# A change to a kernel

A Trainium2 kernel in Tile for eight cores. Each change is traced through the code before it is run; then its result is given, and at the end why.

## The inputs

From the reference program:

~~~python
kernel_name = 'mk_flamingo_gated_d1_seqx_r8_1472a2'
~~~

The reference program's inputs, by name, type and shape, before any split over the cores:

~~~text
x: bfloat16 [4, 256, 256]
ctx_2048: bfloat16 [4, 1601, 256]
g_xattn: bfloat16 [1]
g_ffn: bfloat16 [1]
L0_xattn_Wq: bfloat16 [256, 256]
L0_xattn_bq: bfloat16 [256]
L0_xattn_Wkv: bfloat16 [256, 512]
L0_xattn_bkv: bfloat16 [512]
L0_xattn_Wp: bfloat16 [256, 256]
L0_xattn_bp: bfloat16 [256]
L0_ffn_router_w: bfloat16 [64, 256]
L0_ffn_gate_up_proj: bfloat16 [64, 128, 256]
L0_ffn_down_proj: bfloat16 [64, 256, 64]
L0_ffn_shared_gate_w: bfloat16 [64, 256]
L0_ffn_shared_up_w: bfloat16 [64, 256]
L0_ffn_shared_down_w: bfloat16 [256, 64]
L0_ffn_shared_expert_gate_w: bfloat16 [1, 256]
~~~

## The kernel

This version passes the check below. Parts that the changes do not touch are left out, as marked.

~~~python
import math
import concourse.bass as bass
import concourse.tile as tile
from concourse import mybir
f32 = mybir.dt.float32
bf16 = mybir.dt.bfloat16
f16 = mybir.dt.float16
ALU = mybir.AluOpType
ACT = mybir.ActivationFunctionType
AX = mybir.AxisListType
PSUM = bass.MemoryType.PSUM
RG = [list(range(8))]
NCH = 51
QB = 256
NQB = 4
MAGIC = 12582912.0
LN255 = math.log(255.0)
PAD = -30000.0
LEAD = 15
BETA = 0.3
FILL = 0.7
DENSITY = 0.45
WIN = 1.7
AXES = ("core_a", "core_b", "hbm")
def input_shard_spec():
    return {
        "L0_ffn_gate_up_proj": (AXES, None, None),
        "L0_ffn_down_proj": (AXES, None, None),
    }
def kernel(tc, ins, outs):
    nc = tc.nc
    ET = mybir.EngineType
    from contextlib import ExitStack
    with ExitStack() as es:
        cp = es.enter_context(tc.tile_pool(name="const", bufs=1))
        wk = es.enter_context(tc.tile_pool(name="work", bufs=2))
        pp = es.enter_context(tc.tile_pool(name="ps", bufs=1, space=PSUM))
        with tc.manual_schedule(engines={ET.PE, ET.Activation, ET.DVE, ET.Pool}):
            body(tc, nc, ins, outs, cp, wk, pp, es)
def body(tc, nc, ins, outs, cp, wk, pp, es):
    from contextlib import ExitStack
    pro = ExitStack()
    pr = pro.enter_context(tc.tile_pool(name="pro", bufs=1))
# ... lines 44 to 47 left out
    def ps2(shape=(128, 1024), dt=f32):
        return pp.tile(list(shape), dt, tag="mx", name="mx", bufs=2)
    def ps1(shape=(128, 512), dt=f32):
        return pp.tile(list(shape), dt, tag="st", name="st", bufs=3)
    def psa(shape=(128, 512), dt=f32):
        return pp.tile(list(shape), dt, tag="acc", name="acc", bufs=1)
    pid = nc.sync.partition_id()
    wqkv = pr.tile([128, 2, 768], bf16, name="wqkv")
    nc.scalar.dma_start(out=wqkv[:, :, 256:768], in_=ins["L0_xattn_Wkv"][:, :].rearrange("(k p) n -> p k n", p=128))
    bkv = pr.tile([128, 512], bf16, name="bkv")
# ... lines 58 to 60 left out
    bqb = pr.tile([128, 256], bf16, name="bqb")
    nc.scalar.dma_start(out=bqb[:], in_=ins["L0_xattn_bq"][:].unsqueeze(0).to_broadcast([128, 256]))
    xt = pr.tile([128, 256], bf16, name="xt")
    nc.sync.dma_start(out=xt[:], in_=x[bass.ds(pid * 128, 128), :])
    cxl = pr.tile([128, 7, 256], bf16, tag="c35", name="cxl", bufs=2)
# ... lines 66 to 69 left out
    gts = cp.tile([128, 2, 1], bf16, name="gts")
    nc.sync.dma_start(out=gts[:, 0, :], in_=ins["g_xattn"][:].unsqueeze(0).to_broadcast([128, 1]))
    nc.sync.dma_start(out=gts[:, 1, :], in_=ins["g_ffn"][:].unsqueeze(0).to_broadcast([128, 1]))
    gun = pr.tile([128, 8, 256], bf16, name="gun")
    nc.sync.dma_start(out=gun[:], in_=ins["L0_ffn_gate_up_proj"][:, :, :].rearrange("e n f -> n e f"))
    dn = pr.tile([128, 2, 8, 64], bf16, name="dn")
    for k in range(2):
        nc.sync.dma_start(out=dn[:, k], in_=ins["L0_ffn_down_proj"][:, k * 128:(k + 1) * 128, :].rearrange("e p i -> p e i"))
    wp = cp.tile([32, 8, 256], bf16, name="wp")
    nc.sync.dma_start(out=wp[:], in_=ins["L0_xattn_Wp"][:, :].rearrange("(r p) f -> p r f", p=32))
    bp = cp.tile([1, 256], bf16, name="bp")
    nc.sync.dma_start(out=bp[:], in_=ins["L0_xattn_bp"][:].unsqueeze(0))
    rwn = cp.tile([65, 256], bf16, name="rwn")
    nc.sync.dma_start(out=rwn[0:64, :], in_=ins["L0_ffn_router_w"][:, :])
    nc.sync.dma_start(out=rwn[64:65, :], in_=ins["L0_ffn_shared_expert_gate_w"][:, :])
    sgun = cp.tile([128, 256], bf16, name="sgun")
    nc.sync.dma_start(out=sgun[0:64, :], in_=ins["L0_ffn_shared_gate_w"][:, :])
    nc.sync.dma_start(out=sgun[64:128, :], in_=ins["L0_ffn_shared_up_w"][:, :])
    sdn = cp.tile([128, 2, 64], bf16, name="sdn")
    nc.sync.dma_start(out=sdn[:], in_=ins["L0_ffn_shared_down_w"][:, :].rearrange("(k p) i -> p k i", p=128))
    xm = cp.tile([128, NQB, 256], bf16, name="xm")
# ... lines 91 to 93 left out
    identf = cp.tile([128, 128], f32, name="identf")
    nc.gpsimd.memset(identf[:], 1.0)
    nc.gpsimd.affine_select(out=identf[:], in_=identf[:], compare_op=ALU.is_equal, fill=0.0, base=0, pattern=[[-1, 128]], channel_multiplier=1)
    identb = cp.tile([128, 128], bf16, name="identb")
    nc.gpsimd.tensor_copy(identb[:], identf[:])
    identh = cp.tile([128, 128], f16, name="identh")
    nc.gpsimd.tensor_copy(identh[:], identf[:])
    onesb = cp.tile([128, 128], bf16, name="onesb")
    nc.gpsimd.memset(onesb[:], 1.0)
    zerob = cp.tile([128, 256], bf16, name="zerob")
    nc.gpsimd.memset(zerob[:], 0.0)
    chalf = cp.tile([128, 1], f32, name="chalf")
    nc.gpsimd.memset(chalf[:], -0.5)
    cmagic = cp.tile([128, 1], f32, name="cmagic")
    nc.gpsimd.memset(cmagic[:], MAGIC)
    cnmagic = cp.tile([128, 1], f32, name="cnmagic")
    nc.gpsimd.memset(cnmagic[:], -MAGIC)
    onesf = cp.tile([1, 2], f32, name="onesf")
    nc.gpsimd.memset(onesf[:], 1.0)
    onesh = cp.tile([128, 32], f16, name="onesh")
    nc.gpsimd.memset(onesh[:], 1.0)
    c1024 = cp.tile([128, 128], f16, name="c1024")
    nc.gpsimd.memset(c1024[:], 1024.0)
    qaug = cp.tile([128, 8, 2, 4, 32], f16, name="qaug")
    kaug = pr.tile([128, 2, NCH, 32], f16, name="kaug")
    padm = cp.tile([128, 2], f32, name="padm")
    def late_constants():
        nc.gpsimd.memset(qaug[:], 0.0)
        nc.gpsimd.memset(qaug[:, :, :, :, 18:19], 1.0)
        nc.gpsimd.memset(kaug[:], 0.0)
        nc.gpsimd.memset(kaug[:, :, :, 16:18], 1.0)
        nc.gpsimd.memset(padm[:], 0.0)
        nc.gpsimd.affine_select(out=padm[:, 0:1], in_=padm[:, 0:1], compare_op=ALU.is_ge, fill=PAD, base=-1, pattern=[[0, 1]], channel_multiplier=1)
        nc.gpsimd.affine_select(out=padm[:, 1:2], in_=padm[:, 1:2], compare_op=ALU.is_ge, fill=PAD, base=-14, pattern=[[0, 1]], channel_multiplier=1)
        nc.gpsimd.affine_select(out=padm[:, 1:2], in_=padm[:, 1:2], compare_op=ALU.is_ge, fill=PAD, base=18, pattern=[[0, 1]], channel_multiplier=-1)
        for h in range(2):
            nc.gpsimd.tensor_copy(kaug[:, h, 48, 18:19], padm[:, 0:1])
            nc.gpsimd.tensor_copy(kaug[:, h, 50, 18:19], padm[:, 1:2])
    sel = cp.tile([128, 2, 18], f32, name="sel")
    sel4 = cp.tile([128, 32], bf16, name="sel4")
    selA = cp.tile([128, 2, 32], f32, name="selA")
    selS = cp.tile([128, 32], f32, name="selS")
    gmask = cp.tile([128, 4, 16], f32, name="gmask")
    corrT = cp.tile([32, 2], f32, name="corrT")
    def selectors():
        nc.gpsimd.memset(sel[:], 0.0)
        nc.gpsimd.memset(selA[:], 0.0)
        nc.gpsimd.memset(selS[:], 0.0)
        nc.gpsimd.memset(gmask[:], 0.0)
        for j in range(2):
            nc.gpsimd.memset(selS[64 + 32 * j:65 + 32 * j, :], 1.0)
        for j in range(4):
            rows = slice(32 * j, 32 * j + 32)
            for h in range(2):
                if j < 2:
                    nc.gpsimd.tensor_copy(sel[rows, h, 0:16], identf[rows, 32 * j + 16 * h:32 * j + 16 * h + 16])
                else:
                    nc.gpsimd.tensor_copy(sel[rows, h, 14 + j:15 + j], identf[rows, 32 * j:32 * j + 1])
            nc.gpsimd.tensor_copy(sel4[rows, :], identf[rows, 32 * j:32 * j + 32])
    ksend = pr.tile([128, 8, 8, 32], f16, tag="c4", name="ksend", bufs=2)
    vsend = pr.tile([128, 8, 7, 32], f32, name="vsend")
    xT = pr.tile([128, 2, 128], bf16, name="xT")
    cxT = pr.tile([128, 7, 2, 128], bf16, tag="c35", name="cxT", bufs=2)
    s6 = cp.tile([128, 6], f32, name="s6")
    mv = cp.tile([128, 2], f32, name="mv")
    ve = cp.tile([128, 1], f32, name="ve")
    rs4 = cp.tile([128, 1], f32, name="rs4")
    bq4 = pr.tile([128, 256], f32, name="bq4")
    def ctx_tr(c0, c1, eng):
        pt = ps1((128, 4, 2, 128), bf16)
        for c in range(c0, c1):
            for k in range(2):
                nc.tensor.transpose(pt[:, c - c0, k, :], cxl[:, c, k * 128:(k + 1) * 128], identb[:])
        f = nc.scalar.copy if eng == 0 else nc.vector.tensor_copy
        f(cxT[:, c0:c1], pt[:, 0:c1 - c0])
    def kv_proj(dst, c):
        nc.tensor.matmul(dst, lhsT=onesb[:], rhs=bkv[:], start=True, stop=False)
        for k in range(2):
            nc.tensor.matmul(dst, lhsT=cxT[:, c, k, :], rhs=wqkv[:, k, 256:768], start=False, stop=(k == 1))
    def quant(dst, src, g0, n):
        sh = [128, n, 16]
        sc = pr.tile(sh, f32, name=f"qs{n}", bufs=2)
        rc = pr.tile(sh, f32, name=f"qr{n}", bufs=2)
        t1 = pr.tile(sh + [16], f32, name=f"qt{n}", bufs=2)
        s4 = src.rearrange("p n (g d) -> p n g d", d=16)
        nc.vector.tensor_reduce(out=sc[:], in_=s4, axis=AX.X, op=ALU.max, apply_absolute_value=True)
        nc.vector.tensor_scalar(out=sc[:], in0=sc[:], scalar1=1.0 / 127.0, scalar2=1e-8, op0=ALU.mult, op1=ALU.max)
        nc.vector.reciprocal(rc[:], sc[:])
        nc.vector.tensor_tensor(out=t1[:], in0=s4, in1=rc[:].unsqueeze(3).to_broadcast(sh + [16]), op=ALU.mult)
        fl = t1[:].rearrange("p n g d -> p (n g d)")
        nc.scalar.activation(fl, fl, ACT.Identity, bias=cmagic[:])
        yield
        nc.vector.tensor_scalar(out=fl, in0=fl, scalar1=MAGIC - 127.0, scalar2=MAGIC + 127.0, op0=ALU.max, op1=ALU.min)
        for i in range(n):
            nc.vector.scalar_tensor_tensor(
                out=ksend[:, :, g0 + i, :].rearrange("p s (h d) -> p s h d", h=2),
                in0=t1[:, i].rearrange("p (s h) d -> p s h d", h=2), scalar=-MAGIC,
                in1=sc[:, i].rearrange("p (s h) -> p s h", h=2).unsqueeze(3).to_broadcast([128, 8, 2, 16]),
                op0=ALU.add, op1=ALU.mult)
        yield
    nc.vector.bn_stats(s6[:], xt[:])
    nc.vector.bn_aggr(mv[:], s6[:])
    nc.vector.tensor_scalar(out=ve[:], in0=mv[:, 1:2], scalar1=1e-5, scalar2=None, op0=ALU.add)
    nc.gpsimd.tensor_tensor(out=rs4[:], in0=ve[:], in1=chalf[:], op=ALU.pow)
    nc.gpsimd.tensor_scalar(out=rs4[:], in0=rs4[:], scalar1=-0.25, scalar2=0.0, op0=ALU.mult, op1=ALU.add)
    nc.gpsimd.tensor_scalar(out=bq4[:], in0=bqb[:], scalar1=0.25, scalar2=0.0, op0=ALU.mult, op1=ALU.add)
    late_constants()
    def kvpair(cs):
        t = ps2((128, 2, 512))
        for n, c in enumerate(cs):
            kv_proj(t[:, n, :], c)
        return t
    def vout(t, n, c):
        nc.scalar.copy(vsend[:, :, c, :], t[:, n, 256:512].rearrange("p (s m) -> p s m", s=8))
    pt = ps1((128, 4, 2, 128), bf16)
    for k in range(2):
        nc.tensor.transpose(pt[:, 1, k, :], xt[:, k * 128:(k + 1) * 128], identb[:])
    for k in range(2):
        nc.tensor.transpose(pt[:, 0, k, :], cxl[:, 6, k * 128:(k + 1) * 128], identb[:])
    nc.scalar.copy(xT[:], pt[:, 1])
    nc.scalar.copy(cxT[:, 6], pt[:, 0])
    ctx_tr(0, 2, 0)
    ctx_tr(2, 6, 1)
# ... lines 217 to 219 left out
    csb = pr.tile([128, 256], f32, name="csb")
    nc.scalar.copy(csb[:], pcs[:, 0:256])
    tD = ps2((128, 2, 512))
    for k in range(2):
        nc.tensor.matmul(tD[:, 1, 0:256], lhsT=xT[:, k, :], rhs=wqkv[:, k, 0:256], start=(k == 0), stop=(k == 1))
    kv_proj(tD[:, 0, :], 6)
    kq = pr.tile([128, 2, 256], f32, name="kq")
    nc.vector.scalar_tensor_tensor(out=kq[:, 1, :], in0=csb[:], scalar=mv[:, 0:1], in1=tD[:, 1, 0:256], op0=ALU.mult, op1=ALU.subtract)
    nc.vector.scalar_tensor_tensor(out=kq[:, 1, :], in0=kq[:, 1, :], scalar=rs4[:], in1=bq4[:], op0=ALU.mult, op1=ALU.add)
    nc.scalar.copy(kq[:, 0, :], tD[:, 0, 0:256])
    vout(tD, 0, 6)
    qD = quant(None, kq[:], 6, 2)
    tA = kvpair((0, 1))
    next(qD)
    qA = quant(None, tA[:, :, 0:256], 0, 2)
    next(qA)
    next(qD)
    vout(tA, 0, 0)
    vout(tA, 1, 1)
    tB = kvpair((2, 3))
    qB = quant(None, tB[:, :, 0:256], 2, 2)
    next(qB)
    next(qA)
    vout(tB, 0, 2)
    vout(tB, 1, 3)
    tC = kvpair((4, 5))
    qC = quant(None, tC[:, :, 0:256], 4, 2)
    next(qC)
    next(qB)
    next(qC)
    vout(tC, 0, 4)
    vout(tC, 1, 5)
    recvk = pr.tile([128, 8, 256], f16, tag="c4", name="recvk", bufs=2)
    recvv = pr.tile([128, 8, 224], f32, name="recvv")
    with tc.collective(replica_groups=RG, shared_outs=[recvk[:]], sems=1) as cc:
        inc = cc.remote_dma_broadcast_einops(recvk[:], ksend[:].rearrange("p s c n -> p (s c n)"), remote_sem=cc.sems[0], rearrange="R p (S t) -> S p R t")
        cc.wait_inc(cc.sems[0], inc, acquire=[recvk[:]])
    with tc.collective(replica_groups=RG, shared_outs=[recvv[:]], sems=1) as cc:
        inc = cc.remote_dma_broadcast_einops(recvv[:], vsend[:].rearrange("p s c n -> p (s c n)"), remote_sem=cc.sems[0], rearrange="R p (S t) -> S p R t")
        cc.wait_inc(cc.sems[0], inc, acquire=[recvv[:]])
    selectors()
    rk = recvk[:].rearrange("p r (c h d) -> p r c h d", c=8, h=2)
    KT = [cp.tile([128, 1920], f16, name=f"KT{h}") for h in range(2)]
    QT1 = [cp.tile([128, 1024], f16, name=f"QT1_{h}") for h in range(2)]
    QT2 = [cp.tile([128, 1024], f16, name=f"QT2_{h}") for h in range(2)]
    def k_copy(h, eng, i0, i1):
        for i in range(i0, i1):
            eng(kaug[:, h, 8 * i:8 * i + 8, 0:16], rk[:, :, i, h, :])
    def k_rest(h, eng):
        for c, r in ((48, 0), (49, 7), (50, 6)):
            eng(kaug[:, h, c, 0:16], rk[:, r, 6, h, :])
    def k_tr(h, b, eng):
        pt = ps1((128, 4, 128), f16)
        for i in range(4):
            c = (b * 4 + i) * 4
            nc.tensor.transpose(pt[:, i, :], kaug[:, h, c:c + 4, :].rearrange("p c n -> p (c n)"), identh[:])
        eng(KT[h][:, b * 512:(b + 1) * 512], pt[:].rearrange("p i n -> p (i n)"))
    def k_tr_rest(h, eng):
        pt = ps1((32, 3, 128), f16)
        for i in range(3):
            nc.tensor.transpose(pt[:, i, :], kaug[:, h, 48 + i, :], identh[:])
        eng(KT[h][0:32, 1536:1920], pt[:].rearrange("p i n -> p (i n)"))
    def q_copy(h, eng):
        for rep in range(4):
            eng(qaug[:, :, h, rep, 0:16], rk[:, :, 7, h, :])
    def qtr(dst, t, h):
        nc.tensor.transpose(dst, qaug[:, t, h, :, :].rearrange("p r c -> p (r c)"), identh[:])
    def q_tr(h, t0, n, eng):
        pt = ps1((128, 512), f16)
        for t in range(n):
            qtr(pt[:, t * 128:(t + 1) * 128], t0 + t, h)
        eng(QT1[h][:, t0 * 128:(t0 + n) * 128], pt[:, 0:n * 128])
    V, S, G = nc.vector.tensor_copy, nc.scalar.copy, nc.gpsimd.tensor_copy
    q_copy(0, V)
    k_copy(0, V, 0, 6)
    k_rest(0, S)
    q_tr(0, 0, 2, S)
    k_tr(0, 0, V)
    k_tr(0, 1, S)
    k_tr(0, 2, S)
    k_tr_rest(0, S)
    q_copy(1, S)
    k_copy(1, G, 0, 6)
    k_rest(1, G)
    pmax = cp.tile([128, 2, 8, 8], f32, name="pmax")
    nm = cp.tile([128, 2, 8], f32, name="nm")
    vi = cp.tile([128, NCH, 32], f16, name="vi")
    svb = cp.tile([128, 32], f32, name="svb")
    corr = cp.tile([128, 32], f32, name="corr")
    units = [(qb, h) for qb in range(NQB) for h in range(2)]
    def p1_steps(qb, h):
        lt = lambda j, t: QT1[h][32 * j:32 * j + 32, t * 128:(t + 1) * 128]
        kt = lambda j, a, b: KT[h][32 * j:32 * j + 32, a:b]
        def full(t, g):
            def f():
                two = ps2()
                j0, blk = 2 * (g % 2), g // 2
                for q in range(2):
                    nc.tensor.matmul(two[:, q * 512:(q + 1) * 512], lhsT=lt(j0 + q, t), rhs=kt(j0 + q, blk * 512, (blk + 1) * 512), start=True, stop=True)
                nc.vector.tensor_reduce(out=pmax[:, h, t, g:g + 1], in_=two[:], axis=AX.X, op=ALU.max)
            return f
        def rest():
            two = ps2((128, 2, 512))
            ts = slice(2 * qb, 2 * qb + 2)
            for i in range(2):
                nc.tensor.matmul(two[:, i, 0:275], lhsT=lt(0, 2 * qb + i), rhs=kt(0, 1536, 1811), start=True, stop=True)
            nc.vector.tensor_reduce(out=pmax[:, h, ts, 6], in_=two[:, :, 0:275], axis=AX.X, op=ALU.max)
            nc.vector.tensor_reduce(out=nm[:, h, ts], in_=pmax[:, h, ts, 0:7], axis=AX.X, op=ALU.max, negate=True)
            nb4 = nm[:, h, ts].unsqueeze(2).to_broadcast([128, 2, 4])
            nc.vector.tensor_scalar(out=qaug[:, ts, h, :, 16], in0=nb4, scalar1=LN255, scalar2=None, op0=ALU.add)
            nc.vector.scalar_tensor_tensor(out=qaug[:, ts, h, :, 17], in0=nb4, scalar=LN255, in1=qaug[:, ts, h, :, 16], op0=ALU.add, op1=ALU.subtract)
        return [full(2 * qb + g // 6, g % 6) for g in range(12)] + [rest]
    def qt2(qb, h):
        pt = ps1((128, 256), f16)
        for t2 in range(2):
            qtr(pt[:, t2 * 128:(t2 + 1) * 128], 2 * qb + t2, h)
        nc.scalar.copy(QT2[h][:, qb * QB:(qb + 1) * QB], pt[:])
    lo = [(((0, 2 * b), (0, 2 * b + 1)), ((1, 2 * b), (1, 2 * b + 1))) for b in range(6)]
    hi = [(((2, 2 * b), (2, 2 * b + 1)), ((3, 2 * b), (3, 2 * b + 1))) for b in range(6)]
    last = (((0, 12), (0, 13)), ((0, 14),))
    cid = lambda j, i: 4 * i + j if i < 12 else 36 + i
    accS = {}
    orecvs = {}
    ust = {}
    def st_fill(u, k, prs):
        qb, h = units[u]
        d = ust[(u, k)] = {"chunks": [cid(j, i) for pr in prs for (j, i) in pr]}
        n = len(d["chunks"]) * 256
        E = d["E"] = wk.tile([128, 1024], f16, name="E", bufs=5)
        off = 0
        dsts = []
        for pr in prs:
            dst = ps1()
            for q, (j, i) in enumerate(pr):
                nc.tensor.matmul(dst[:, q * 256:(q + 1) * 256], lhsT=KT[h][32 * j:32 * j + 32, i * 128:(i + 1) * 128], rhs=QT2[h][32 * j:32 * j + 32, qb * QB:(qb + 1) * QB], start=True, stop=True)
            m = len(pr) * 256
            nc.scalar.activation(E[:, off:off + m], dst[:, 0:m], ACT.Exp)
            off += m
        R = d["R"] = wk.tile([128, 1024], f16, name="R", bufs=4)
        nc.gpsimd.tensor_scalar(out=R[:, 0:n], in0=E[:, 0:n], scalar1=1.0, scalar2=1024.0, op0=ALU.mult, op1=ALU.add)
    def accmm(u, k):
        if u not in accS:
# ... lines 362 to 365 left out
        def av(q):
            g = q % 2
            nc.tensor.matmul(acc[32 * g:32 * g + 32, 0:256], lhsT=vi[:, d["chunks"][q], :], rhs=d["R"][:, q * 256:(q + 1) * 256], start=(k == 0 and q < 2), stop=True, skip_group_check=True)
        def sm(q):
            g = 3 if q == 3 else 2
            nc.tensor.matmul(acc[32 * g:32 * g + 32, 0:256], lhsT=onesh[:], rhs=d["E"][:, q * 256:(q + 1) * 256], start=(k == 0 and q in (0, 3)), stop=True, skip_group_check=True)
        for f, q in ((sm, 0), (av, 0), (av, 1), (sm, 1), (av, 2), (av, 3), (sm, 2), (sm, 3)):
            if q < n:
                f(q)
    def acc_out(u):
        a = wk.tile([128, 256], f32, name=f"accS{units[u][1]}", bufs=2)
        nc.scalar.copy(a[:], accS[u][0][:, 0:256])
        accS[u][1] = a
    def exchange(qb, src):
        orecv = wk.tile([32, 8, 32], bf16, name="orecv", bufs=4)
        with tc.collective(replica_groups=RG, shared_outs=[orecv[:]], sems=1) as cc:
            inc = cc.remote_dma_broadcast_einops(orecv[:], src[:], remote_sem=cc.sems[0], rearrange="R p (S t) -> S p R t")
            cc.wait_inc(cc.sems[0], inc, acquire=[orecv[:]])
        orecvs[qb] = orecv
    def finish(qb):
        po = ps1((128, 4, 18))
        for t in range(2):
            for h in range(2):
                nc.tensor.matmul(po[:, 2 * t + h, :], lhsT=accS[2 * qb + h][1][:, t * 128:(t + 1) * 128], rhs=sel[:, h, :], start=True, stop=True)
        r4 = wk.tile([128, 4, 1], f32, name="r4")
        nc.vector.tensor_reduce(out=r4[:, :, 0], in_=po[:, :, 16:18], axis=AX.X, op=ALU.add)
        nc.vector.reciprocal(r4[:], r4[:])
        nc.vector.tensor_scalar(out=r4[:], in0=r4[:], scalar1=1e-8, scalar2=None, op0=ALU.max)
        pn = wk.tile([128, 2, 32], f32, name="pn")
        pg = pn[:].rearrange("p t (h d) -> p (t h) d", h=2)
        nc.vector.tensor_tensor(out=pg.rearrange("p (t h) d -> p t h d", h=2), in0=po[:, :, 0:16].rearrange("p (t h) d -> p t h d", h=2), in1=corr[:].rearrange("p (h d) -> p h d", h=2).unsqueeze(1).to_broadcast([128, 2, 2, 16]), op=ALU.subtract)
        nc.vector.tensor_tensor(out=pg, in0=pg, in1=r4[:].to_broadcast([128, 4, 16]), op=ALU.mult)
        yield
        pt = ps1()
        for t in range(2):
            nc.tensor.transpose(pt[0:32, t * 128:(t + 1) * 128], pn[:, t, :], identf[:])
        pay = wk.tile([32, 256], bf16, name="pay", bufs=4)
        nc.scalar.copy(pay[:], pt[0:32, 0:256])
        yield
        yield
        yield
        exchange(qb, pay)
    tg = cp.tile([128, 2], f32, name="tg")
    hg = cp.tile([128, 1], f32, name="hg")
    wsend = pr.tile([128, 3072], bf16, name="wsend")
    wall = cp.tile([128, 8, 3072], bf16, name="wall")
    rwT = cp.tile([128, 2, 65], f32, name="rwT")
    sgT = cp.tile([128, 2, 128], bf16, name="sgT")
    sdT = cp.tile([64, 256], bf16, name="sdT")
    vfl = recvv[:].rearrange("p r n -> p (r n)")
    def v_scale():
        vm = cp.tile([128, 32], f32, name="vm")
        nc.vector.tensor_reduce(out=vm[:], in_=vfl.rearrange("p (c n) -> p n c", n=32), axis=AX.X, op=ALU.max, apply_absolute_value=True)
        yield
        yield
        pv = ps1()
        nc.tensor.transpose(pv[0:32, 0:128], vm[:], identf[:])
        vmx = cp.tile([32, 1], f32, name="vmx")
        nc.vector.tensor_reduce(out=vmx[:], in_=pv[0:32, 0:128], axis=AX.X, op=ALU.max)
        vmb = cp.tile([32, 128], f32, name="vmb")
        nc.vector.tensor_scalar(out=vmb[:], in0=identf[0:32, :], scalar1=0.0, scalar2=vmx[:], op0=ALU.mult, op1=ALU.add)
        yield
        pv2 = ps1()
        nc.tensor.matmul(pv2[:, 0:32], lhsT=vmb[:], rhs=identf[0:32, 0:32], start=True, stop=True)
        nc.vector.tensor_scalar(out=svb[:], in0=pv2[:, 0:32], scalar1=1.0 / 127.0, scalar2=1e-8, op0=ALU.mult, op1=ALU.max)
        rvb = cp.tile([128, 32], f32, name="rvb")
        nc.vector.reciprocal(rvb[:], svb[:])
        nc.gpsimd.tensor_tensor(out=vfl.rearrange("p (c n) -> p c n", n=32), in0=vfl.rearrange("p (c n) -> p c n", n=32), in1=rvb[:].unsqueeze(1).to_broadcast([128, 56, 32]), op=ALU.mult)
        yield
        yield
        yield
        yield
        nc.scalar.activation(vfl, vfl, ACT.Identity, bias=cmagic[:])
        vq = pr.tile([128, 8, 7, 32], f16, tag="c35", name="vq", bufs=2)
        vqf = vq[:].rearrange("p r c n -> p (r c n)")
        nc.scalar.activation(vqf, vfl, ACT.Identity, bias=cnmagic[:])
        yield
        yield
        yield
        for i in range(6):
            nc.vector.tensor_scalar(out=vi[:, 8 * i:8 * i + 8, :], in0=vq[:, :, i, :], scalar1=-127.0, scalar2=127.0, op0=ALU.max, op1=ALU.min)
        for c, r in ((48, 0), (49, 7), (50, 6)):
            nc.vector.tensor_scalar(out=vi[:, c, :], in0=vq[:, r, 6, :], scalar1=-127.0, scalar2=127.0, op0=ALU.max, op1=ALU.min)
        yield
        pv = ps1()
        for c in range(NCH):
            nc.tensor.matmul(pv[:, 0:32], lhsT=c1024[:], rhs=vi[:, c, :], start=(c == 0), stop=(c == NCH - 1))
        nc.vector.tensor_tensor(out=corr[:], in0=pv[:, 0:32], in1=svb[:], op=ALU.mult)
        nc.vector.tensor_tensor(out=sel[:, :, 0:16], in0=sel[:, :, 0:16], in1=svb[:].rearrange("p (h d) -> p h d", h=2), op=ALU.mult)
        yield
        pc = ps1()
        nc.tensor.matmul(pc[0:32, 0:2], lhsT=corr[0:1, :], rhs=onesf[:], start=True, stop=True)
        nc.vector.tensor_reduce(out=corrT[:], in_=identf[0:32, 0:32].rearrange("p (h c) -> p h c", h=2), axis=AX.X, op=ALU.add)
        nc.vector.tensor_tensor(out=corrT[:], in0=corrT[:], in1=pc[0:32, 0:2], op=ALU.mult)
        for h in range(2):
            nc.gpsimd.tensor_copy(selA[:, h, 16 * h:16 * h + 16], sel[:, h, 0:16])
    def w_gu(k):
        pt = ps1((128, 8, 128), bf16)
        for e in range(8):
            nc.tensor.transpose(pt[:, e, :], gun[:, e, k * 128:(k + 1) * 128], identb[:])
        for gu in range(2):
            nc.scalar.copy(wsend[:, gu * 1024 + k * 512:gu * 1024 + (k + 1) * 512].rearrange("p (e i) -> p e i", e=8), pt[:, :, gu * 64:(gu + 1) * 64])
    def w_dn():
        pt = ps1((128, 4, 2, 128), bf16)
        for p in range(4):
            for k in range(2):
                nc.tensor.transpose(pt[:, p, k, :], dn[:, k, 2 * p:2 * p + 2, :].rearrange("p e i -> p (e i)"), identb[:])
        nc.scalar.copy(wsend[:, 2048:3072], pt[:].rearrange("p q k n -> p (q k n)"))
    def w_gather():
        with tc.collective(replica_groups=RG, shared_outs=[wall[:]], sems=1) as cc:
            inc = cc.remote_dma_broadcast_einops(wall[:], wsend[:], remote_sem=cc.sems[0], repeat="R p f -> S p R f")
            cc.wait_inc(cc.sems[0], inc, acquire=[wall[:]])
    def w_small():
        pt = ps1((128, 1024), bf16)
# ... lines 480 to 492 left out
        def __init__(self, tag):
            self.tag, self.owner, self.users = tag, None, []
# ... lines 495 to 499 left out
    def op(engs, fn, deps=(), alloc=(), use=(), act=2000):
        o = Op()
        o.engs, o.fn, o.alloc, o.end, o.eng, o.bonus, o.act = engs, fn, list(alloc), None, None, 0.0, act
        o.deps = [d for d in deps if d is not None] + [b.owner for b in use if b.owner is not None]
        for b in alloc:
            b.owner = o
            b.users.append(o)
        for b in use:
            b.users.append(o)
        ops.append(o)
        return o
# ... lines 511 to 563 left out
    copier = {"S": nc.scalar.copy, "V": nc.vector.tensor_copy}
    elementwise = {"V": nc.vector, "G": nc.gpsimd}
    yo3 = cp.tile([96, 256], bf16, name="yo3")
    def tail_ops(qb, arrived):
        T = {}
        def tt(shape, dt, name):
            if name not in T:
                T[name] = tail_pool[0].tile(shape, dt, name=name, bufs=4)
            return T[name]
# ... lines 573 to 575 left out
        def out_proj(hf):
            def f(e):
                orecv = orecvs[qb]
                if hf == 0:
                    po = T["po"] = small()
                    nc.tensor.matmul(po[:, 0:256], lhsT=onesb[0:1, :], rhs=bp[:], start=True, stop=False, skip_group_check=True)
                po = T["po"]
                for r in range(4 * hf, 4 * hf + 4):
                    for j in range(4):
                        nc.tensor.matmul(po[32 * j:32 * j + 32, 0:256], lhsT=orecv[:, r, :], rhs=wp[:, r, :], start=False, stop=(r == 7), skip_group_check=True)
            return f
        def x1_stats(e):
            x1 = tt([128, 256], f32, "x1")
            nc.vector.scalar_tensor_tensor(out=x1[:], in0=T["po"][:, 0:256], scalar=tg[:, 0:1], in1=xm[:, qb, :], op0=ALU.mult, op1=ALU.add)
            s6 = tt([128, 6], f32, "ts6")
            nc.vector.bn_stats(s6[:], x1[:])
            m2 = tt([128, 2], f32, "tm2")
            nc.vector.bn_aggr(m2[:], s6[:])
            r2 = tt([128, 1], f32, "tr2")
            nc.vector.tensor_scalar(out=r2[:], in0=m2[:, 1:2], scalar1=1e-5, scalar2=None, op0=ALU.add)
        def rstd(e):
            nc.gpsimd.tensor_tensor(out=T["tr2"][:], in0=T["tr2"][:], in1=chalf[:], op=ALU.pow)
        def norm(e):
            hh = tt([128, 256], f32, "hh")
            nc.vector.tensor_scalar(out=hh[:], in0=T["x1"][:], scalar1=T["tm2"][:, 0:1], scalar2=T["tr2"][:], op0=ALU.subtract, op1=ALU.mult)
        def h_tr(e):
            ph = T["ph"] = small()
            for k in range(2):
                nc.tensor.transpose(ph[:, k * 128:(k + 1) * 128], T["hh"][:, k * 128:(k + 1) * 128], identf[:])
        def h_b(e):
            hTb = tt([128, 2, 128], bf16, "hTb")
            copier[e](hTb[:].rearrange("p k n -> p (k n)"), T["ph"][:, 0:256])
        def h_f(e):
            hT = tt([128, 2, 128], f32, "hT")
            copier[e](hT[:].rearrange("p k n -> p (k n)"), T["ph"][:, 0:256])
        def logits(e):
            pl = T["pl"] = small()
            for k in range(2):
                nc.tensor.matmul(pl[:, 0:65], lhsT=T["hT"][:, k, :], rhs=rwT[:, k, :], start=(k == 0), stop=(k == 1))
            for k in range(2):
                nc.tensor.matmul(pl[:, 128:256], lhsT=T["hTb"][:, k, :], rhs=sgT[:, k, :], start=(k == 0), stop=(k == 1))
        def lg_copy(e):
            lg = tt([128, 256], f32, "lg")
            copier[e](lg[:, 0:65], T["pl"][:, 0:65])
            copier[e](lg[:, 128:256], T["pl"][:, 128:256])
        def top8(e):
            lg = T["lg"]
            t8 = tt([128, 8], f32, "t8")
            nc.vector.max(t8[:], lg[:, 0:64])
            nmx = tt([128, 1], f32, "nmx")
            nc.vector.tensor_scalar(out=nmx[:], in0=t8[:, 0:1], scalar1=-1.0, scalar2=None, op0=ALU.mult)
            lr = tt([128, 64], f32, "lr")
            nc.vector.match_replace(lr[:], t8[:], lg[:, 0:64], -1e30)
        def exps(e):
            lg = T["lg"]
            ea = tt([128, 64], f32, "ea")
            eb = tt([128, 64], f32, "eb")
            nc.scalar.activation(ea[:], lg[:, 0:64], ACT.Exp, bias=T["nmx"][:])
            nc.scalar.activation(eb[:], T["lr"][:], ACT.Exp, bias=T["nmx"][:])
        def shared_tanh(e):
            lg = T["lg"]
            sg = tt([128, 1], f32, "sg")
            ths = tt([128, 64], f32, "ths")
            nc.scalar.activation(sg[:], lg[:, 64:65], ACT.Tanh, scale=0.5)
            nc.scalar.activation(ths[:], lg[:, 128:192], ACT.Tanh, scale=0.5)
        def weights(e):
            cm = tt([128, 64], f32, "cm")
            cs = tt([128, 1], f32, "cs")
            nc.vector.scalar_tensor_tensor(out=cm[:], in0=T["ea"][:], scalar=1.0, in1=T["eb"][:], op0=ALU.mult, op1=ALU.subtract, accum_out=cs[:])
            nc.vector.reciprocal(cs[:], cs[:])
            nc.vector.scalar_tensor_tensor(out=cm[:], in0=cm[:], scalar=cs[:], in1=gmask[:].rearrange("p j e -> p (j e)"), op0=ALU.mult, op1=ALU.mult)
            cw = tt([128, 16], f32, "cw")
            nc.vector.tensor_reduce(out=cw[:], in_=cm[:].rearrange("p (j e) -> p e j", j=4), axis=AX.X, op=ALU.add)
        def shared(e):
            lg, sg, ths = T["lg"], T["sg"], T["ths"]
            nc.gpsimd.tensor_scalar(out=sg[:], in0=sg[:], scalar1=0.5, scalar2=0.5, op0=ALU.mult, op1=ALU.add)
            nc.gpsimd.tensor_tensor(out=sg[:], in0=sg[:], in1=hg[:], op=ALU.mult)
        def shared2(e):
            lg, sg, ths = T["lg"], T["sg"], T["ths"]
            nc.vector.scalar_tensor_tensor(out=ths[:], in0=ths[:], scalar=1.0, in1=lg[:, 128:192], op0=ALU.add, op1=ALU.mult)
            acts = tt([128, 64], bf16, "acts")
            nc.vector.scalar_tensor_tensor(out=acts[:], in0=ths[:], scalar=sg[:], in1=lg[:, 192:256], op0=ALU.mult, op1=ALU.mult)
        def gate_up(qt, gu):
            def f(e):
                if gu == 0:
                    T["gu", qt] = small((128, 2, 256))
                t = T["gu", qt]
                for k in range(2):
                    w0 = gu * 1024 + k * 512 + qt % 2 * 256
                    for j in range(4):
                        nc.tensor.matmul(t[32 * j:32 * j + 32, gu, :], lhsT=T["hTb"][:, k, 0:32], rhs=wall[:, 2 * j + qt // 2, w0:w0 + 256], start=(gu == 0 and k == 0), stop=(k == 1), skip_group_check=True)
            return f
        def tanh(qt):
            def f(e):
                if qt == 0:
                    T["th"] = tail_pool[0].tile([128, 4, 256], f32, name="th", bufs=3)
                nc.scalar.activation(T["th"][:, qt, :], T["gu", qt][:, 0, :], ACT.Tanh, scale=0.5)
            return f
        def gated(qt):
            def f(e):
                t, th = T["gu", qt], T["th"]
                nc.vector.scalar_tensor_tensor(out=th[:, qt, :], in0=th[:, qt, :], scalar=1.0, in1=t[:, 0, :], op0=ALU.add, op1=ALU.mult)
                nc.vector.tensor_tensor(out=th[:, qt, :], in0=th[:, qt, :], in1=t[:, 1, :], op=ALU.mult)
            return f
        def weigh(qt):
            def f(e):
                act = tt([128, 1024], bf16, "act")
                elementwise[e].tensor_tensor(out=act[:, qt * 256:(qt + 1) * 256].rearrange("p (e i) -> p e i", e=4), in0=T["th"][:, qt, :].rearrange("p (e i) -> p e i", e=4), in1=T["cw"][:, qt * 4:qt * 4 + 4].unsqueeze(2).to_broadcast([128, 4, 64]), op=ALU.mult)
            return f
        def act_tr(hf):
            def f(e):
                pa = T["pa", hf] = small((128, 1024), bf16)
                for b in range(4):
                    nc.tensor.transpose(pa[:, b * 128:(b + 1) * 128], T["act"][:, (hf * 4 + b) * 128:(hf * 4 + b + 1) * 128], identb[:])
                if hf == 1:
                    nc.tensor.transpose(pa[0:64, 512:640], T["acts"][:], identb[:])
            return f
        def a_copy(hf):
            def f(e):
                aT = tt([128, 8, 128], bf16, "aT")
                copier[e](aT[:].rearrange("p b n -> p (b n)")[:, hf * 512:(hf + 1) * 512], T["pa", hf][:, 0:512])
            return f
        def as_copy(e):
            asT = tt([64, 128], bf16, "asT")
            copier[e](asT[:], T["pa", 1][0:64, 512:640])
        def down(hf):
            def f(e):
                if hf == 0:
                    T["y"] = small()
                y = T["y"]
                for b in range(4 * hf, 4 * hf + 4):
                    for j in range(4):
                        w0 = 2048 + (b % 4) * 256
                        nc.tensor.matmul(y[32 * j:32 * j + 32, 0:256], lhsT=T["aT"][:, b, 32 * j:32 * j + 32], rhs=wall[:, 2 * j + b // 4, w0:w0 + 256], start=(b == 0), stop=(b == 7), skip_group_check=True)
                if hf == 1:
                    nc.tensor.matmul(y[0:32, 0:256], lhsT=T["asT"][:, 0:32], rhs=sdT[:], start=False, stop=True, skip_group_check=True)
            return f
        def y_copy(e):
            ysb = tt([128, 256], bf16, "ysb")
            copier[e](ysb[:], T["y"][:, 0:256])
        c0 = 32 * (qb % 3)
        def y_sum(e):
            T["pf"] = small()
            nc.tensor.matmul(T["pf"][c0:c0 + 32, 0:256], lhsT=sel4[:], rhs=T["ysb"][:], start=True, stop=True)
        def y_out(e):
            dst = yo3[c0:c0 + 32, :] if qb < 3 else tt([32, 256], bf16, "yo")[:]
            nc.vector.tensor_tensor(out=dst, in0=T["pf"][c0:c0 + 32, 0:256], in1=T["x1"][c0:c0 + 32, :], op=ALU.add)
# ... lines 723 to 746 left out
        sh = op({"G": 0.35}, shared, [sht])
        sh = op({"V": 0.4}, shared2, [sh, sht])
# ... lines 749 to 761 left out
    def gather(src, dst, stores):
        def f(e):
            every = tail_pool[0].tile(list(dst), bf16, name=f"every{len(stores)}")
            with tc.collective(replica_groups=RG, shared_outs=[every[:]], sems=1) as cc:
                inc = cc.remote_dma_broadcast_einops(every[:], src(), remote_sem=cc.sems[0], repeat="R p f -> S p R f")
                cc.wait_inc(cc.sems[0], inc, acquire=[every[:]])
            for qb, p0 in stores:
                nc.sync.dma_start(out=out[qb * QB:(qb + 1) * QB, :].rearrange("(r p) f -> p r f", p=32), in_=every[p0:p0 + 32])
        return f
    def last_finish():
        F = {}
        def mm(h):
            def f(e):
                po = F["po", h] = ps1((32, 2, 256))
                a = accS[6 + h][1]
                nc.tensor.matmul(po[:, 1, :], lhsT=selS[:], rhs=a[:], start=True, stop=True, skip_group_check=True)
                nc.tensor.matmul(po[:, 0, :], lhsT=selA[:, h, :], rhs=a[:], start=True, stop=True, skip_group_check=True)
            return f
        def rec(h):
            def f(e):
                fr = tail_pool[0].tile([32, 2, 256], f32, name="fr", bufs=2)
                r, F["n", h] = fr[:, 0, :], fr[:, 1, :]
                F["r", h] = r
                nc.vector.reciprocal(r, F["po", h][:, 1, :])
                nc.vector.tensor_scalar(out=r, in0=r, scalar1=1e-8, scalar2=None, op0=ALU.max)
            return f
        def nrm(h):
            def f(e):
                nc.vector.scalar_tensor_tensor(out=F["n", h], in0=F["po", h][:, 0, :], scalar=corrT[:, h:h + 1], in1=F["r", h], op0=ALU.subtract, op1=ALU.mult)
            return f
        def add(e):
            F["pay"] = wk.tile([32, 256], bf16, name="pay", bufs=4)
            nc.vector.tensor_tensor(out=F["pay"][:], in0=F["n", 0], in1=F["n", 1], op=ALU.add)
        def exch(e):
            exchange(3, F["pay"])
        return mm, rec, nrm, add, exch
    def endgame(s0):
# ... lines 799 to 808 left out
        def acc_op(s, prev):
            u, k = divmod(s, 13)
            al = [accb[7]] if u == 7 and k == 0 else []
            us = [accb[6]] if u == 6 else [accb[7]]
            us = [] if al else us
            return op({"T": 0.56}, lambda e: accmm(u, k), [prev, Rop.get(s), state.get("out6")], al, us + [Eb[s], Rb[s]])
        def out_op(u, prev):
            return op({"S": 0.27}, lambda e: acc_out(u), [prev], [], [accb[u]])
        def qt_op():
            b = Buf("st")
            def a(e):
                pt = state["pt"] = ps1((128, 256), f16)
                for t2 in range(2):
                    qtr(pt[:, t2 * 128:(t2 + 1) * 128], 6 + t2, 1)
            def c(e):
                copier[e](QT2[1][:, 3 * QB:4 * QB], state["pt"][:])
            first = op({"V": 1.4}, None)
            op({"T": 0.3}, a, [first], [b])
            return op({"S": 0.27, "V": 0.33}, c, [], [], [b])
        def step(s, prs, q):
            u, k = divmod(s, 13)
            qb, h = units[u]
            d = ust[(u, k)] = {"chunks": [cid(j, i) for pr in prs for (j, i) in pr]}
            n = len(d["chunks"]) * 256
            b = Buf("mx")
            Eb[s], Rb[s] = Buf("E"), Buf("R")
            def st(e):
                d["ps"] = ps2()
                for qq in range(2):
                    for x, pr in enumerate(prs):
                        if qq < len(pr):
                            j, i = pr[qq]
                            nc.tensor.matmul(d["ps"][:, x * 512 + qq * 256:x * 512 + (qq + 1) * 256], lhsT=KT[h][32 * j:32 * j + 32, i * 128:(i + 1) * 128], rhs=QT2[h][32 * j:32 * j + 32, qb * QB:(qb + 1) * QB], start=True, stop=True)
            def ex(e):
                d["E"] = wk.tile([128, 1024], f16, name="E", bufs=5)
                nc.scalar.activation(d["E"][:, 0:n], d["ps"][:, 0:n], ACT.Exp)
            def rnd(e):
                R = d["R"] = wk.tile([128, 1024], f16, name="R", bufs=4)
                elementwise[e].tensor_scalar(out=R[:, 0:n], in0=d["E"][:, 0:n], scalar1=1.0, scalar2=1024.0, op0=ALU.mult, op1=ALU.add)
            op({"T": 0.28}, st, [q], [b], (), 900)
            e1 = op({"S": 0.92}, ex, [], [Eb[s]], [b])
# ... lines 850 to 852 left out
        for s in range(s0, NS):
            u, k = divmod(s, 13)
            if k == 0:
                los, his = list(lo), list(hi)
                q7 = qt_op()
            prs = last if k == 12 else (None, None)
            if k < 12:
                a = (his if len(his) >= len(los) else los)
                prs = a.pop(0)
            step(s, prs, q7 if u == 7 else None)
        mm, rec, nrm, add, exch = last_finish()
        fin = []
        for s in range(s0 - 3, NS):
            prev = acc_op(s, prev)
            if s % 13 == 12:
                u = s // 13
                h = u - 6
                o = out_op(u, prev)
                state["out6"] = o if u == 6 else None
                b = Buf("st")
                o = op({"T": 0.9}, mm(h), [o], [b])
                r = op({"V": 0.75}, rec(h), [], [], [b])
                fin.append(op({"V": 0.4}, nrm(h), [r], [], [b]))
        o = op({"V": 0.3}, add, fin)
        o = op({"G": 1.0}, exch, [o])
        a2a = op({"N": 1.4}, None, [o])
        t3, T3, f3 = tail_ops(3, a2a)
        ts = [tail_ops(qb, f3 if qb == 9 else None)[0] for qb in range(3)]
        o = op({"G": 1.0}, gather(lambda: yo3[:], (96, 8, 256), [(0, 0), (1, 32), (2, 64)]), ts + [a2a])
        g = op({"G": 1.0}, gather(lambda: T3["yo"][:], (32, 8, 256), [(3, 0)]), [t3])
        op({"N": 4.0}, None, [g]).bonus = 50.0
        pro.close()
        tail_pool.append(es.enter_context(tc.tile_pool(name="tail", bufs=1)))
        run_ops()
    p1 = []
    for u, (qb, h) in enumerate(units):
        sts = p1_steps(qb, h)
        p1 += [(f, u if k == 12 else None) for k, f in enumerate(sts)]
    ready = {}
    def run_p1(i):
        if i < len(p1):
            p1[i][0]()
            if p1[i][1] is not None:
                ready[p1[i][1]] = i
    jobs = []
    def run_jobs():
        for g in list(jobs):
            if next(g, 1) == 1:
                jobs.remove(g)
    def seq(*fs):
        for f in fs:
            f()
            yield
    jobs.append(v_scale())
    jobs.append(seq(
        lambda: q_tr(1, 0, 2, S), lambda: k_tr(1, 0, S), lambda: k_tr(1, 1, S), lambda: (k_tr(1, 2, S), k_tr_rest(1, S)),
        lambda: q_tr(0, 2, 3, S), lambda: q_tr(1, 2, 3, S), lambda: q_tr(0, 5, 3, S), lambda: q_tr(1, 5, 3, S),
        lambda: w_gu(0), lambda: w_gu(1), w_dn, w_gather, w_small))
    for i in range(LEAD):
        run_p1(i)
        run_jobs()
        if 0 in ready and ready[0] == i - 1:
            qt2(*units[0])
    NS = 13 * 8
    s0 = NS - LEAD
    cur = None
    for s in range(s0):
# ... lines 920 to 926 left out
        if k == 12:
            prs = last
        else:
            want = his if (i % 13) % 2 == 0 else los
            prs = (want or his or los).pop(0)
        st_fill(u, k, prs)
        run_p1(i)
        if s >= 3:
            u3, k3 = divmod(s - 3, 13)
            accmm(u3, k3)
            if k3 == 12:
                acc_out(u3)
                if u3 % 2 == 1:
                    jobs.append(finish(u3 // 2))
        run_jobs()
    cur = (los, his)
    while jobs:
        run_jobs()
    endgame(s0)
~~~

## The check

Each version is built for the chip and then run in the instruction-level simulator with its race detector on. The run must end, and the outputs must be finite and agree with the reference within bounds. A version can fail by a data race, a semaphore race, a deadlock, NaN or inf, wrong values, a read of memory that it has not written, or a refusal by the build. The simulator fills memory that was never written with NaN and refuses most reads of bytes that still belong to an earlier tile. Tile gives a tile its slot at its first write; tiles of one tag take their slots in the order in which the code first writes them, while other ready work may be reordered; a deadlock over slots is found when the kernel is built.

## Change 1, to the kernel above

~~~diff
--- before.py
+++ after.py
@@ -150,7 +150,7 @@
                 else:
                     nc.gpsimd.tensor_copy(sel[rows, h, 14 + j:15 + j], identf[rows, 32 * j:32 * j + 1])
             nc.gpsimd.tensor_copy(sel4[rows, :], identf[rows, 32 * j:32 * j + 32])
-    ksend = pr.tile([128, 8, 8, 32], f16, tag="c4", name="ksend", bufs=2)
+    ksend = [pr.tile([128, 8, 4, 32], f16, name=f"ksend{i}") for i in range(2)]
     vsend = pr.tile([128, 8, 7, 32], f32, name="vsend")
     xT = pr.tile([128, 2, 128], bf16, name="xT")
     cxT = pr.tile([128, 7, 2, 128], bf16, tag="c35", name="cxT", bufs=2)
@@ -170,11 +170,11 @@
         nc.tensor.matmul(dst, lhsT=onesb[:], rhs=bkv[:], start=True, stop=False)
         for k in range(2):
             nc.tensor.matmul(dst, lhsT=cxT[:, c, k, :], rhs=wqkv[:, k, 256:768], start=False, stop=(k == 1))
-    def quant(dst, src, g0, n):
+    def quant(src, to, n, e2):
         sh = [128, n, 16]
-        sc = pr.tile(sh, f32, name=f"qs{n}", bufs=2)
-        rc = pr.tile(sh, f32, name=f"qr{n}", bufs=2)
-        t1 = pr.tile(sh + [16], f32, name=f"qt{n}", bufs=2)
+        sc = pr.tile(sh, f32, name=f"qs{n}", bufs=3)
+        rc = pr.tile(sh, f32, name=f"qr{n}", bufs=3)
+        t1 = pr.tile(sh + [16], f32, name=f"qt{n}", bufs=3)
         s4 = src.rearrange("p n (g d) -> p n g d", d=16)
         nc.vector.tensor_reduce(out=sc[:], in_=s4, axis=AX.X, op=ALU.max, apply_absolute_value=True)
         nc.vector.tensor_scalar(out=sc[:], in0=sc[:], scalar1=1.0 / 127.0, scalar2=1e-8, op0=ALU.mult, op1=ALU.max)
@@ -183,13 +183,17 @@
         fl = t1[:].rearrange("p n g d -> p (n g d)")
         nc.scalar.activation(fl, fl, ACT.Identity, bias=cmagic[:])
         yield
-        nc.vector.tensor_scalar(out=fl, in0=fl, scalar1=MAGIC - 127.0, scalar2=MAGIC + 127.0, op0=ALU.max, op1=ALU.min)
+        e2.tensor_scalar(out=fl, in0=fl, scalar1=MAGIC - 127.0, scalar2=MAGIC + 127.0, op0=ALU.max, op1=ALU.min)
+        if e2 is nc.gpsimd:
+            e2.tensor_scalar(out=fl, in0=fl, scalar1=1.0, scalar2=-MAGIC, op0=ALU.mult, op1=ALU.add)
         for i in range(n):
-            nc.vector.scalar_tensor_tensor(
-                out=ksend[:, :, g0 + i, :].rearrange("p s (h d) -> p s h d", h=2),
-                in0=t1[:, i].rearrange("p (s h) d -> p s h d", h=2), scalar=-MAGIC,
-                in1=sc[:, i].rearrange("p (s h) -> p s h", h=2).unsqueeze(3).to_broadcast([128, 8, 2, 16]),
-                op0=ALU.add, op1=ALU.mult)
+            a = t1[:, i].rearrange("p (s h) d -> p s h d", h=2)
+            b = sc[:, i].rearrange("p (s h) -> p s h", h=2).unsqueeze(3).to_broadcast([128, 8, 2, 16])
+            o = to[i][0][:, :, to[i][1], :].rearrange("p s (h d) -> p s h d", h=2)
+            if e2 is nc.gpsimd:
+                e2.tensor_tensor(out=o, in0=a, in1=b, op=ALU.mult)
+            else:
+                e2.scalar_tensor_tensor(out=o, in0=a, scalar=-MAGIC, in1=b, op0=ALU.add, op1=ALU.mult)
         yield
     nc.vector.bn_stats(s6[:], xt[:])
     nc.vector.bn_aggr(mv[:], s6[:])
@@ -228,46 +232,24 @@
     nc.vector.scalar_tensor_tensor(out=kq[:, 1, :], in0=kq[:, 1, :], scalar=rs4[:], in1=bq4[:], op0=ALU.mult, op1=ALU.add)
     nc.scalar.copy(kq[:, 0, :], tD[:, 0, 0:256])
     vout(tD, 0, 6)
-    qD = quant(None, kq[:], 6, 2)
-    tA = kvpair((0, 1))
-    next(qD)
-    qA = quant(None, tA[:, :, 0:256], 0, 2)
-    next(qA)
-    next(qD)
-    vout(tA, 0, 0)
-    vout(tA, 1, 1)
-    tB = kvpair((2, 3))
-    qB = quant(None, tB[:, :, 0:256], 2, 2)
-    next(qB)
-    next(qA)
-    vout(tB, 0, 2)
-    vout(tB, 1, 3)
-    tC = kvpair((4, 5))
-    qC = quant(None, tC[:, :, 0:256], 4, 2)
-    next(qC)
-    next(qB)
-    next(qC)
-    vout(tC, 0, 4)
-    vout(tC, 1, 5)
-    recvk = pr.tile([128, 8, 256], f16, tag="c4", name="recvk", bufs=2)
+    k0, k1 = ksend
+    V, S, G = nc.vector.tensor_copy, nc.scalar.copy, nc.gpsimd.tensor_copy
+    recvk = [pr.tile([128, 8, 128], f16, name=f"recvk{i}") for i in range(2)]
     recvv = pr.tile([128, 8, 224], f32, name="recvv")
-    with tc.collective(replica_groups=RG, shared_outs=[recvk[:]], sems=1) as cc:
-        inc = cc.remote_dma_broadcast_einops(recvk[:], ksend[:].rearrange("p s c n -> p (s c n)"), remote_sem=cc.sems[0], rearrange="R p (S t) -> S p R t")
-        cc.wait_inc(cc.sems[0], inc, acquire=[recvk[:]])
-    with tc.collective(replica_groups=RG, shared_outs=[recvv[:]], sems=1) as cc:
-        inc = cc.remote_dma_broadcast_einops(recvv[:], vsend[:].rearrange("p s c n -> p (s c n)"), remote_sem=cc.sems[0], rearrange="R p (S t) -> S p R t")
-        cc.wait_inc(cc.sems[0], inc, acquire=[recvv[:]])
-    selectors()
-    rk = recvk[:].rearrange("p r (c h d) -> p r c h d", c=8, h=2)
+    def all_to_all(dst, src):
+        with tc.collective(replica_groups=RG, shared_outs=[dst[:]], sems=1) as cc:
+            inc = cc.remote_dma_broadcast_einops(dst[:], src[:].rearrange("p s c n -> p (s c n)"), remote_sem=cc.sems[0], rearrange="R p (S t) -> S p R t")
+            cc.wait_inc(cc.sems[0], inc, acquire=[dst[:]])
+    rk = [r[:].rearrange("p r (c h d) -> p r c h d", c=4, h=2) for r in recvk]
     KT = [cp.tile([128, 1920], f16, name=f"KT{h}") for h in range(2)]
     QT1 = [cp.tile([128, 1024], f16, name=f"QT1_{h}") for h in range(2)]
     QT2 = [cp.tile([128, 1024], f16, name=f"QT2_{h}") for h in range(2)]
     def k_copy(h, eng, i0, i1):
         for i in range(i0, i1):
-            eng(kaug[:, h, 8 * i:8 * i + 8, 0:16], rk[:, :, i, h, :])
+            eng(kaug[:, h, 8 * i:8 * i + 8, 0:16], rk[i // 2 > 0][:, :, i if i < 2 else i - 2, h, :])
     def k_rest(h, eng):
         for c, r in ((48, 0), (49, 7), (50, 6)):
-            eng(kaug[:, h, c, 0:16], rk[:, r, 6, h, :])
+            eng(kaug[:, h, c, 0:16], rk[0][:, r, 2, h, :])
     def k_tr(h, b, eng):
         pt = ps1((128, 4, 128), f16)
         for i in range(4):
@@ -281,7 +263,7 @@
         eng(KT[h][0:32, 1536:1920], pt[:].rearrange("p i n -> p (i n)"))
     def q_copy(h, eng):
         for rep in range(4):
-            eng(qaug[:, :, h, rep, 0:16], rk[:, :, 7, h, :])
+            eng(qaug[:, :, h, rep, 0:16], rk[0][:, :, 3, h, :])
     def qtr(dst, t, h):
         nc.tensor.transpose(dst, qaug[:, t, h, :, :].rearrange("p r c -> p (r c)"), identh[:])
     def q_tr(h, t0, n, eng):
@@ -289,18 +271,35 @@
         for t in range(n):
             qtr(pt[:, t * 128:(t + 1) * 128], t0 + t, h)
         eng(QT1[h][:, t0 * 128:(t0 + n) * 128], pt[:, 0:n * 128])
-    V, S, G = nc.vector.tensor_copy, nc.scalar.copy, nc.gpsimd.tensor_copy
-    q_copy(0, V)
-    k_copy(0, V, 0, 6)
-    k_rest(0, S)
+    qD = quant(kq[:], [(k0, 2), (k0, 3)], 2, nc.gpsimd)
+    tA = kvpair((0, 1))
+    next(qD)
+    qA = quant(tA[:, :, 0:256], [(k0, 0), (k0, 1)], 2, nc.vector)
+    next(qA)
+    next(qD)
+    vout(tA, 0, 0)
+    vout(tA, 1, 1)
+    tB = kvpair((2, 3))
+    next(qA)
+    all_to_all(recvk[0], k0)
+    qB = quant(tB[:, :, 0:256], [(k1, 0), (k1, 1)], 2, nc.vector)
+    next(qB)
+    vout(tB, 0, 2)
+    vout(tB, 1, 3)
+    tC = kvpair((4, 5))
+    qC = quant(tC[:, :, 0:256], [(k1, 2), (k1, 3)], 2, nc.vector)
+    next(qC)
+    next(qB)
+    q_copy(0, S)
+    k_copy(0, S, 0, 2)
     q_tr(0, 0, 2, S)
-    k_tr(0, 0, V)
-    k_tr(0, 1, S)
-    k_tr(0, 2, S)
-    k_tr_rest(0, S)
-    q_copy(1, S)
-    k_copy(1, G, 0, 6)
-    k_rest(1, G)
+    k_tr(0, 0, S)
+    next(qC)
+    all_to_all(recvk[1], k1)
+    vout(tC, 0, 4)
+    vout(tC, 1, 5)
+    all_to_all(recvv, vsend)
+    selectors()
     pmax = cp.tile([128, 2, 8, 8], f32, name="pmax")
     nm = cp.tile([128, 2, 8], f32, name="nm")
     vi = cp.tile([128, NCH, 32], f16, name="vi")
@@ -328,7 +327,7 @@
             nb4 = nm[:, h, ts].unsqueeze(2).to_broadcast([128, 2, 4])
             nc.vector.tensor_scalar(out=qaug[:, ts, h, :, 16], in0=nb4, scalar1=LN255, scalar2=None, op0=ALU.add)
             nc.vector.scalar_tensor_tensor(out=qaug[:, ts, h, :, 17], in0=nb4, scalar=LN255, in1=qaug[:, ts, h, :, 16], op0=ALU.add, op1=ALU.subtract)
-        return [full(2 * qb + g // 6, g % 6) for g in range(12)] + [rest]
+        return [full(2 * qb + n // 2 % 2, 2 * (n // 4) + n % 2) for n in range(12)] + [rest]
     def qt2(qb, h):
         pt = ps1((128, 256), f16)
         for t2 in range(2):
@@ -899,15 +898,21 @@
         for g in list(jobs):
             if next(g, 1) == 1:
                 jobs.remove(g)
+    def later(n, g):
+        for _ in range(n):
+            yield
+        yield from g
     def seq(*fs):
         for f in fs:
             f()
             yield
-    jobs.append(v_scale())
     jobs.append(seq(
+        lambda: (k_copy(0, S, 2, 6), k_rest(0, S)), lambda: k_tr(0, 1, S), lambda: (k_tr(0, 2, S), k_tr_rest(0, S)),
+        lambda: (q_copy(1, S), k_copy(1, G, 0, 6), k_rest(1, G)), lambda: None,
         lambda: q_tr(1, 0, 2, S), lambda: k_tr(1, 0, S), lambda: k_tr(1, 1, S), lambda: (k_tr(1, 2, S), k_tr_rest(1, S)),
         lambda: q_tr(0, 2, 3, S), lambda: q_tr(1, 2, 3, S), lambda: q_tr(0, 5, 3, S), lambda: q_tr(1, 5, 3, S),
         lambda: w_gu(0), lambda: w_gu(1), w_dn, w_gather, w_small))
+    jobs.append(later(8, v_scale()))
     for i in range(LEAD):
         run_p1(i)
         run_jobs()
~~~

### Trace

**Step 1. The diff, hunk by hunk.**
(a) `ksend` becomes two f16 tiles [128, 8, 4, 32] with their own names, no longer tag `c4`.
(b) `quant(src, to, n, e2)` gets `bufs=3` for `qs2`, `qr2`, `qt2`, a per-chunk destination list and a choice of engine for its second half.
(c) The projection schedule moves below the helpers; `recvk` becomes two f16 tiles [128, 8, 128]; `all_to_all` wraps the collective; `rk` becomes a list of two views.
(d) `k_copy`, `k_rest`, `q_copy` take new indices into `rk`.
(e) The first K/Q copies and transposes are interleaved with the exchanges, and three collectives run instead of two.
(f) `p1_steps` visits its twelve `full` calls in another order.
(g) The remaining h=0 work, and the h=1 copies, go into `seq`; `v_scale()` is wrapped as `later(8, v_scale())`.

**Step 2. Space.** `ksend` and `recvk` were 4096 bytes each per partition; now each is 2 × 2048. The third `quant` buffer adds 128 + 128 + 2048 = 2304 bytes. Growth is small, and the total cannot be formed from the printed lines.

**Step 3. Does each half of the exchange carry the right chunk?** qD writes `[(k0, 2), (k0, 3)]`, so slot 2 is chunk 6 and slot 3 is q. qA writes k0 slots 0, 1; qB writes k1 slots 0, 1 (chunks 2, 3); qC writes k1 slots 2, 3 (chunks 4, 5). `rk[i // 2 > 0]` with `i if i < 2 else i - 2` gives i=0 → k0 slot 0, i=2 → k1 slot 0, i=5 → k1 slot 3. `k_rest` reads slot 2 and `q_copy` slot 3 of `rk[0]`. Both send tiles are full before their `all_to_all`: `next(qA)` and the second `next(qD)` precede the first, and the second `next(qB)` and `next(qC)` precede the second. The mapping holds.

**Step 4. Is the GpSimd half of `quant` legal and equal?** qD touches `t1`, `sc` and `k0`, all SBUF, so the Trainium skill's rule that GpSimd cannot reach PSUM is kept; the PSUM read of other chunks stays in the VectorE half. After clamping, `1.0 * x - MAGIC` is the exact small integer, and the product with `sc` is the one that the fused VectorE form gives. This closes on `e2.tensor_tensor(out=o, in0=a, in1=b, op=ALU.mult)`.

**Step 5. Slots of `qt2` and `mx`.** Four `quant` calls share three slots; qC is the fourth and needs a slot that an earlier call has freed. qD's last read is issued by the second `next(qD)` and qA's by the second `next(qA)`, both before `next(qC)`. For `mx`, the order is tD, tA, tB, tC over two slots. tB needs tD drained (`vout(tD, 0, 6)` and the `kq` reads come earlier). tC needs tA drained, by the first `next(qA)` and the two `vout(tA, ...)`, all earlier. The first `two = ps2()` of phase 1 takes tB's slot, read by qB and `vout(tB, ...)`, earlier; no circular wait appears.

**Step 6. Can ScalarE stall the exchange?** `q_copy(0, S)` waits for `recvk[0]`. Sending k1 needs qC's second half on VectorE, whose ScalarE activation was issued by the first `next(qC)`, ahead of `q_copy`. So no core's k0 or k1 send depends on a copy waiting for a peer in a circle. `vout(tC, ...)` follows on ScalarE, before `all_to_all(recvv, vsend)`. All seven `vsend` chunks are written by then.

**Step 7. Is KT ready for the new p1 order?** `full(2 * qb + n // 2 % 2, 2 * (n // 4) + n % 2)`: n=0..3 use g=0,1 (block 0) for both t; n=4..7 block 1; n=8..11 block 2. Every (t, g) pair appears once. Block 0 comes from `k_tr(0, 0, S)`, chunks 0..15, filled by `k_copy(0, S, 0, 2)`. In the LEAD loop `run_p1(i)` precedes `run_jobs()`. Call 0 does the remaining copies, call 1 `k_tr(0, 1)`, call 2 block 2 and the rest. p1(4) at i=4 needs block 1 and p1(8) block 2; both are earlier. p1(12) uses `rest`. p1(13) begins h=1: `q_tr(1, 0, 2)` is call 5, `k_tr(1, 0)` call 6. These close.

**Step 8. When is `vi` written, now that `v_scale` is late?** Number the `run_jobs()` calls from 0. `later(8, ...)` yields on calls 0 to 7, so the first piece of `v_scale` runs on call 8. Its pieces are: 0 the `vm` reduce; 1 nothing; 2 the `vmb` part; 3 the `pv2` part and the GpSimd multiply; 4, 5, 6 nothing (four yields follow the multiply); 7 the activations and `vq`; 8, 9 nothing; 10 the `vi` writes; 11 `corr` and `sel`; 12 `corrT`. Piece 10 therefore runs on call 8 + 10 = 18. Formerly it ran on call 10.

**Step 9. When is `vi` first read?** LEAD is 15, so the first loop makes calls 0 to 14. In the main loop the body of trip s ends with `run_jobs()`, which is call 15 + s: s=0 is call 15, s=1 call 16, s=2 call 17, s=3 call 18. But within trip s=3, `if s >= 3:` gives `u3, k3 = divmod(0, 13)`, and `accmm(0, 0)` stands above `run_jobs()`. Its `av` issues `lhsT=vi[:, d["chunks"][q], :]`. So the matmul is traced before the `nc.vector.tensor_scalar(out=vi[...])` of call 18.

**Step 10. Does anything else write `vi` or hold the matmul back?** The only printed writers are the two loops in `v_scale`. The tile comes from `cp` and has no memset. Lines 362 to 365 and 920 to 926 are left out; the printed code around them shows no other writer. Dependencies follow program order, so a read traced ahead of the write gets no wait on it; the later write instead waits for the read. On trip 3 the weights for `lo` or `hi` chunks are bytes that nothing has written. `vq` and `corr` are not concerned: the generator writes and reads them in order, and outside it only `finish` reads `corr`, much later.

**Step 11. Remaining places.** From s=4, `vi` was written by call 18, so only trip 3 reads early. `sel` is first read by `finish(0)`, much later, and `w_gather` at call 16 is only four calls later than before.

**Step 12. Weighing.** The mapping, slots and exchanges close. The late `v_scale` misses by one call: `accmm(0, 0)` reads `vi` before any write, on every schedule. The forecast is a read of never-written memory; the NaN that would follow in the accumulator is its consequence.

Verdict before the run: it reads memory that it has not written, or goes out of bounds (chance of passing: 5 in 100).

### Result

The version read memory that it had not written, or went out of bounds.

~~~text
concourse.bass_interp.WorkerFailure: Worker process crashed during simulation: 1 (exit code 1), 2 (exit code 1), 3 (exit code 1), 4 (exit code 1), 5 (exit code 1), 6 (exit code 1), 7 (exit code 1), 8 (exit code 1)
Worker 1 raised RuntimeError: Attempt to read data for sbuf tensor vi_384 (id: 75) accessed memory that's uninitialized
(The other workers' errors are in this exception's `raised`, and on stderr.)
~~~

## Trying a fix

Steps 8 and 9 already found it: the uninitialized tile `vi_384` in worker 1's message is `vi`, read by `accmm(0, 0)` in trip s=3 above the `run_jobs()` call 18 that writes it. `later(8, v_scale())` must delay by at most 7 calls, so that the writes fall on call 17.

~~~diff
--- before.py
+++ after.py
@@ -913,5 +913,5 @@
         lambda: q_tr(0, 2, 3, S), lambda: q_tr(1, 2, 3, S), lambda: q_tr(0, 5, 3, S), lambda: q_tr(1, 5, 3, S),
         lambda: w_gu(0), lambda: w_gu(1), w_dn, w_gather, w_small))
-    jobs.append(later(8, v_scale()))
+    jobs.append(later(7, v_scale()))
     for i in range(LEAD):
         run_p1(i)
~~~

With 7 empty calls, piece 10 runs on call 17, at the end of trip s=2, so all 51 chunks of `vi` are written in program order before `accmm(0, 0)` in trip 3. `corr` and `sel` follow on call 18, well before `finish(0)`. No tile or space is added. The remaining risk is a fault hidden so far in the split exchange or the `st` slots, whose recount shows none. Chance of passing: 89 in 100.

The patched version passed the check.

The pass confirms that with 7 empty calls the `vi` writes on call 17 precede their first read, and that no hidden fault in the split exchange or the `st` slots stops the check; the patched version was not run on a chip. The recount of the `st` slots that the try speaks of is not printed; step 5 counts only `qt2` and `mx`, so for the `st` slots the pass alone speaks. The patch cures the fault: the real values are written before the read. It gives up one call of the delay meant for `v_scale()`. Moving `run_jobs()` above `accmm` was another place, not tried.

## Why change 1 failed

The deciding rule is that dependencies follow program order: a read traced ahead of the write gets no wait on it, and the write waits for the read, so no schedule could have saved trip 3. In the starting kernel `jobs.append(v_scale())` put the writes on call 10, inside the first loop of `LEAD` calls and well before any `accmm`.

A chip would be harmed too: the matmul would take whatever bytes lie in `vi` as weights, and unit 0's accumulator would be wrong.

The trace in hindsight. The forecast was right, and by the real cause. Steps 8 and 9 decided it, and both recount correctly.

Two side remarks in step 11 are false. "only four calls later than before" is five: `seq` gained five entries ahead of `w_gather`, moving it from call 11 to call 16. "`sel` is first read by `finish(0)`" is wrong: `v_scale` itself reads it one piece after `vi`, at call 19 in the failing version and call 18 in the patched version, in the multiply by `svb`.

Step 10 leaves lines 362 to 365 and 920 to 926 open as possible writers of `vi`; the message settles that no earlier write had covered all the bytes read.

To carry over. When a generator that produces a tile is delayed in a round-robin job list, count its yields to the call that writes the tile, and compare with the trip that first reads it, noting whether the read stands before or after the job call in that trip.
